# A change to a kernel

A Trainium2 kernel in raw Bass. Each change is traced through the code before it is run; then its result is given, and at the end why.

## The inputs

From the reference program:

~~~python
kernel_name = 'mk_xattn_ffn_d4_seqx_r8_8037a9'
~~~

The reference program's inputs, by name, type and shape:

~~~text
x: float32 [32, 56, 128]
ctx_768: float32 [32, 1500, 96]
mask_BxS2_bf1: bool [32, 1500]
L0_xattn_Wq: float32 [128, 128]
L0_xattn_bq: float32 [128]
L0_xattn_Wkv: float32 [256, 96]
L0_xattn_bkv: float32 [256]
L0_xattn_Wo: float32 [128, 128]
L0_xattn_bo: float32 [128]
L0_ffn_gate_w: float32 [9, 128]
L0_ffn_dyn_gate_w: float32 [8, 64, 128]
L0_ffn_dyn_up_w: float32 [8, 64, 128]
L0_ffn_dyn_down_w: float32 [8, 128, 64]
L0_ffn_sh_gate_w: float32 [1, 256, 128]
L0_ffn_sh_up_w: float32 [1, 256, 128]
L0_ffn_sh_down_w: float32 [1, 128, 256]
L1_xattn_Wq: float32 [128, 1024]
L1_xattn_Wk: float32 [96, 1024]
L1_xattn_Wv: float32 [96, 1024]
L1_xattn_Wo: float32 [1024, 128]
L1_xattn_bo: float32 [128]
L1_ffn_router_w: float32 [4, 128, 4]
L1_ffn_router_b: float32 [4, 4]
L1_ffn_ln_g: float32 [4, 4, 128]
L1_ffn_ln_b: float32 [4, 4, 128]
L1_ffn_w1: float32 [4, 4, 128, 512]
L1_ffn_b1: float32 [4, 4, 512]
L1_ffn_w2: float32 [4, 4, 512, 128]
L1_ffn_b2: float32 [4, 4, 128]
L2_xattn_Wq: float32 [128, 128]
L2_xattn_Wk: float32 [96, 128]
L2_xattn_Wv: float32 [96, 128]
L2_xattn_Wo: float32 [128, 128]
L2_ffn_Wg: float32 [8, 128]
L2_ffn_W1: float32 [8, 256, 128]
L2_ffn_W2: float32 [8, 256, 128]
L2_ffn_W3: float32 [8, 128, 256]
L3_xattn_Wq: float32 [128, 128]
L3_xattn_bq: float32 [128]
L3_xattn_Wk: float32 [96, 128]
L3_xattn_bk: float32 [128]
L3_xattn_Wv: float32 [96, 128]
L3_xattn_bv: float32 [128]
L3_ffn_weight: float32 [128, 128]
L3_ffn_bias: float32 [128]
~~~

## The kernel

This version passes the check below. Parts that the changes do not touch are left out, as marked.

~~~python
from contextlib import ExitStack
# ... lines 2 to 7 stand in the diff
ACT = mybir.ActivationFunctionType
AX = mybir.AxisListType
P = 128
D = 128
B, L = 32, 56
S, C = 1500, 96
T = B * L
NT = T // P
KT, NK = 12, 125
BANKS, BK = 3, 500
GT = KT // BANKS
CR = C + 2
CO = C + 1
PAIR = 2 * L
# ... lines 22 to 28 stand in the diff
ONLY = None
ROUND = 12582912.0
class Stage:
    def __init__(self, nc, ctx, name):
# ... lines 33 to 38 left out
    def sb(self, name, shape, dt=F32):
        return self.ctx.enter_context(self.nc.sbuf_tensor(f"{self.name}_{name}", shape, dt))
    def ps(self, name, shape):
        return self.ctx.enter_context(self.nc.psum_tensor(f"{self.name}_{name}", shape, F32))
    def sem(self, name):
        self.sems.append(self.nc.alloc_semaphore(f"{self.name}_{name}"))
        return self.sems[-1]
def chain(eng, sem):
    count = [0]
    def link(ins):
        count[0] += 1
        ins.then_inc(sem, 1)
        eng.wait_ge(sem, count[0])
    return link
def constants(nc, g):
    with ExitStack() as ctx:
        st = Stage(nc, ctx, "const")
        cleared, dved = st.sem("cleared"), st.sem("dve")
        block = ctx.enter_context(nc.Block())
        @block.vector
        def _(dve):
# ... lines 60 to 66 stand in the diff
            pool.memset(g.ident[:], 0.0).then_inc(cleared, 1)
            pool.memset(g.tri[:], 1.0).then_inc(cleared, 1)
            pool.memset(g.hm8[:], 1.0).then_inc(cleared, 1)
            pool.memset(g.hm64[:], 1.0).then_inc(cleared, 1)
# ... lines 71 to 76 left out
            pool.affine_select(out=g.ident[:], in_=g.ident[:], compare_op=ALU.not_equal, fill=1.0, base=0,
# ... lines 78 to 80 left out
            def band(tile, cols, width, n):
                pool.affine_select(out=tile, in_=tile, compare_op=ALU.is_ge, fill=0.0, base=0,
                                   pattern=[[-width, cols]], channel_multiplier=1).then_inc(cleared, 1)
                pool.wait_ge(cleared, n + 1)
                pool.affine_select(out=tile, in_=tile, compare_op=ALU.is_ge, fill=0.0, base=width - 1,
                                   pattern=[[width, cols]], channel_multiplier=-1).then_inc(cleared, 1)
            band(g.hm8[:], 16, 8, 10)
            band(g.hm64[:], 2, 64, 12)
            for tile, cols, width in picks:
                v = tile[:].rearrange("e (c w) -> e c w", w=width)
                pool.affine_select(out=v, in_=v, compare_op=ALU.is_equal, fill=0.0, base=0,
                                   pattern=[[-1, cols], [0, width]], channel_multiplier=1).then_inc(cleared, 1)
            pool.wait_ge(cleared, 17)
            pool.tensor_copy(g.pick_f0[:, 9 * 64:12 * 64].rearrange("e (c w) -> e c w", w=64),
                             g.pick_f0[:, 8 * 64:9 * 64].rearrange("e (c w) -> e c w", c=1).broadcast_to([9, 3, 64])
                             ).then_inc(cleared, 1)
            pool.wait_ge(cleared, 18)
def context_prep(nc, g, ctx_d, mask_d, ctx_t):
    with ExitStack() as ctx:
        st = Stage(nc, ctx, "cprep")
        nat = st.sb("nat", [NK, 2, KT, C])
        tr = st.sb("tr", [CO, 2, S])
        mask8, maskf = st.sb("mask8", [B, S], U8), st.sb("maskf", [B, S])
        ps = [st.ps(f"ps{n}", [P, 512]) for n in range(6)]
        loaded = [st.sem(f"loaded{n}") for n in range(2)]
        stored = [st.sem(f"stored{n}") for n in range(2)]
        mask_in, mask_done, mask_out = st.sem("mask_in"), st.sem("mask_done"), st.sem("mask_out")
        turned, kept, ones = st.sem("turned"), st.sem("kept"), st.sem("ones")
        block = ctx.enter_context(nc.Block())
        ctx_v = ctx_d.rearrange("b (p t) c -> p b (t c)", t=KT)
        @block.sync
        def _(sp):
            sp.dma_start(mask8[:], mask_d).then_inc(mask_in, 16)
            for h in range(2):
                sp.dma_start(nat[:, h, :, :].rearrange("p t c -> p (t c)"), ctx_v[:, h, :]).then_inc(loaded[h], 16)
            sp.wait_ge(mask_done, 2)
            sp.dma_start(ctx_t[:, C + 1, :], maskf[:]).then_inc(mask_out, 16)
            with sp.Fori(1, NP) as i:
                for h in range(2):
                    sp.wait_ge(turned, 6 * i - 3 + 3 * h - 0)
                    sp.dma_start(nat[:, h, :, :].rearrange("p t c -> p (t c)"),
                                 ctx_v[:, bass.ds(2 * i + h, 1), :].rearrange("p o c -> p (o c)")
                                 ).then_inc(loaded[h], 16)
            sp.wait_ge(mask_out, 16)
        @block.tensor
        def _(pe):
            def pair(i, first):
                for h in range(2):
                    pe.wait_ge(loaded[h], 16 * (i + 1))
                    for k in range(BANKS):
                        if not first:
                            pe.wait_ge(kept, 6 * i + 3 * h + k - 5)
                        for q in range(GT):
                            m = pe.transpose(ps[3 * h + k][0:C, q * NK:(q + 1) * NK], nat[:, h, k * GT + q, :],
                                             g.ident[0:NK, 0:NK])
                        m.then_inc(turned, 1)
            pair(0, True)
            with pe.Fori(1, NP) as i:
                pair(i, False)
        @block.vector
        def _(dve):
            dve.memset(tr[C:C + 1, :, :], 1.0).then_inc(ones, 1)
            dve.wait_ge(mask_in, 16)
            dve.tensor_scalar(maskf[:].rearrange("b (t p) -> b t p", t=KT),
                              mask8[:].rearrange("b (p t) -> b t p", t=KT), -1.0, None, ALU.add
                              ).then_inc(mask_done, 1)
            dve.wait_ge(mask_done, 1)
            dve.tensor_scalar(maskf[:], maskf[:], BIG, None, ALU.mult).then_inc(mask_done, 1)
            def pair(i, first):
                for h in range(2):
                    for k in range(BANKS):
                        dve.wait_ge(turned, 6 * i + 3 * h + k + 1)
                        if not first and k == 0:
                            dve.wait_ge(stored[h], 16 * i)
                        dve.tensor_copy(tr[0:C, h, k * BK:(k + 1) * BK], ps[3 * h + k][0:C, 0:BK]).then_inc(kept, 1)
            pair(0, True)
            with dve.Fori(1, NP) as i:
                pair(i, False)
        @block.scalar
        def _(act):
            act.wait_ge(ones, 1)
            with act.Fori(0, NP) as i:
                for h in range(2):
                    act.wait_ge(kept, 6 * i + 3 * h + 3)
                    act.dma_start(ctx_t[bass.ds(2 * i + h, 1), 0:CO, :].rearrange("o r s -> (o r) s"), tr[:, h, :]
                                  ).then_inc(stored[h], 16)
            for h in range(2):
                act.wait_ge(stored[h], 16 * NP)
def renorm(nc, g, name, base, addt=None, scale=None, raw_t=None, norm=True):
    with ExitStack() as ctx:
        st = Stage(nc, ctx, name)
        xc, sq = g.xn, st.sb("sq", [P, NT, D])
        mu, var, rstd = st.sb("mu", [P, NT]), st.sb("var", [P, NT]), st.sb("rstd", [P, NT])
        psa = [st.ps(f"psa{n}", [P, 4, P]) for n in range(4)]
        psb = [st.ps(f"psb{n}", [P, 4, P]) for n in range(4)]
        turned, based, raw_turned, dved = st.sem("turned"), st.sem("based"), st.sem("raw_turned"), st.sem("dved")
        raw_kept, powed, back, varred, normed = (st.sem(x) for x in ("raw_kept", "powed", "back", "varred", "normed"))
        kept = st.sem("kept")
        groups = [(n, 4 * n, min(4 * n + 4, NT)) for n in range(4)]
        block = ctx.enter_context(nc.Block())
        def bc(x, a, b):
            return x[:, a:b].rearrange("p (t o) -> p t o", o=1).broadcast_to([P, b - a, D])
        @block.tensor
        def _(pe):
            for n, a, b in groups if addt is not None else ():
                for t in range(a, b):
                    m = pe.transpose(psa[n][:, t - a, :], addt[:, t * P:(t + 1) * P], g.ident[:])
                m.then_inc(turned, 1)
# ... lines 189 to 194 left out
            for n, a, b in groups if norm else ():
                pe.wait_ge(normed, n + 1)
# ... lines 197 to 202 left out
        def _(dve):
            link = chain(dve, dved)
            for n, a, b in groups:
# ... lines 206 to 208 left out
                if addt is not None:
                    dve.wait_ge(turned, n + 1)
                    dve.tensor_tensor(v, v, psa[n][:, 0:b - a, :], ALU.add).then_inc(based, 1)
                    dve.wait_ge(based, n + 1)
                if norm:
# ... lines 214 to 218 left out
                    dve.tensor_scalar(var[:, a:b], var[:, a:b], 1.0 / D, EPS, ALU.mult, ALU.add).then_inc(varred, 1)
            for n, a, b in groups if norm else ():
                dve.wait_ge(powed, n + 1)
                dve.tensor_tensor(g.xn[:, a:b, :], xc[:, a:b, :], bc(rstd, a, b), ALU.mult).then_inc(normed, 1)
        @block.gpsimd
        def _(pool):
            for n, a, b in groups if norm else ():
                pool.wait_ge(varred, n + 1)
                pool.tensor_tensor(rstd[:, a:b], var[:, a:b], g.half[:, a:b], ALU.pow).then_inc(powed, 1)
        @block.scalar
        def _(act):
            for n, a, b in groups if raw_t is not None else ():
                act.wait_ge(raw_turned, n + 1)
                act.activation(raw_t[:, a * P:b * P].rearrange("p (t c) -> p t c", c=P), psb[n][:, 0:b - a, :],
                               ACT.Copy).then_inc(raw_kept, 1)
            for n, a, b in groups if norm else ():
                act.wait_ge(back, n + 1)
                act.activation(g.xnt[:, a * P:b * P].rearrange("p (t c) -> p t c", c=P), psb[n][:, 0:b - a, :],
                               ACT.Copy).then_inc(kept, 1)
def attention(nc, g, name, ctx_d, ctx_t, heads, kc, scale, loads, turns, masked, q_bias, o_bias, mask_row, vo_direct):
    hc = heads // kc
    with ExitStack() as outer:
        so = Stage(nc, outer, name)
        a_w = so.sb("a", [P, heads, CR])
        vo = so.sb("vo", [CO, heads, D])
        cb = so.sb("cb", [CR, heads])
        ob = so.sb("ob", [P, 1])
        with ExitStack() as ctx:
# ... lines 247 to 249 left out
            ps = [st.ps(f"ps{n}", [P, 512]) for n in range(8)]
            cleared, loaded, made, kept, mixed = (st.sem(x) for x in ("cleared", "loaded", "made", "kept", "masked"))
# ... lines 252 to 275 left out
            def _(sp):
                sp.wait_ge(cleared, len(clears))
                for t, f, src in moves:
                    with nc.allow_non_contiguous_dma(reason="biases as columns"):
                        sp.dma_start(f(t), src).then_inc(loaded, 16)
                sp.wait_ge(loaded, 16 * len(moves))
            @block.tensor
            def _(pe):
                pe.wait_ge(loaded, 16 * len(moves))
                for n, (lhs, rhs, rows, cols, _, _) in enumerate(jobs):
                    if n >= 8:
                        pe.wait_ge(kept, n - 7)
                    if n == nturn:
                        pe.wait_ge(mixed, 1 if vo_direct else 2)
                    if rhs is None:
                        src = lhs()
# ... lines 292 to 297 left out
            def _(dve):
# ... lines 299 to 303 left out
                for n, (_, _, rows, cols, dst, sc) in enumerate(jobs):
                    if n == nturn:
                        dve.wait_ge(kept, nturn) if nturn else None
                        dve.wait_ge(loaded, 16 * len(moves))
                        for q, (dst_w, src_w, w) in enumerate(((wkm, "wkT", CR), (wvm, "wvT", CO))):
# ... lines 309 to 312 left out
                            if heads == 1:
                                ins = dve.tensor_copy(d4, s4)
                            else:
                                m4 = hm[:, 0:hc].rearrange("p (k h c) -> p k h c", k=1, c=1)
                                ins = dve.tensor_tensor(d4, s4.broadcast_to([P, kc, hc, w]),
                                                        m4.broadcast_to([P, kc, hc, w]), ALU.mult)
                            ins.then_inc(mixed, 1)
                    dve.wait_ge(made, n + 1)
                    out, src = dst(), ps[n % 8][0:rows, 0:cols]
# ... lines 322 to 394 stand in the diff
                    n = nq * i + q
                    if not isinstance(n, int) or n > 0:
                        pe.wait_ge(q_kept, n)
# ... lines 398 to 424 stand in the diff
                        if later(i, u, 0):
                            pe.wait_ge(*((kept_dve, 2 * v) if k == 0 else (kept_act, v)))
                    else:
# ... lines 428 to 462 stand in the diff
                    if live(i, u, 0):
                        scores(i, u)
                    if live(i, u, 1):
                        turn(i, u - 1, 0)
                        turn(i, u - 1, 1)
                    if (u - 4) % nu == nu - 1 and live(i, u, 4):
                        project(i + (u - 4) // nu)
                    if live(i, u, 3):
                        o_turn(i, u - 3)
                    if live(i, u, 0) and u == nu - 1:
                        for q in range(nq):
# ... lines 474 to 478 left out
                for q in range(nq):
                    queries(0, q)
                steps(pe, step)
            @block.vector
            def _(dve):
# ... lines 484 to 522 stand in the diff
                        maxima(i, u)
                    if live(i, u, 1):
                        keep(i, u - 1, 0)
                        keep(i, u - 1, 1)
                    if live(i, u, 0) and u == nu - 1:
# ... lines 528 to 567 stand in the diff
                        exps(i, u)
                    if (u - 4) % nu == nu - 1 and live(i, u, 4):
                        out(i + (u - 4) // nu)
                    if live(i, u, 3):
                        o_keep(i, u - 3)
                    if live(i, u, 1):
                        keep(i, u - 1)
                steps(act, step)
def head_rows(x, part):
    if len(x.shape) == 2:
        return x.rearrange("(h k d) c -> k h d c", h=HEADS, k=2)[part]
    return x.rearrange("(h k d) -> k h d", h=HEADS, k=2)[part]
# ... lines 580 to 583 left out
def logits(nc, g, name, xt, experts, w_dram, b_dram, w_turned, out):
    with ExitStack() as ctx:
        st = Stage(nc, ctx, name)
        raw, w, bias = st.sb("raw", [16, D]), st.sb("w", [D, experts]), st.sb("bias", [1, experts])
        psw, psl = st.ps("psw", [P, 512]), st.ps("psl", [P, NT, experts])
        loaded, turned, kept, made, done = (st.sem(x) for x in ("loaded", "turned", "kept", "made", "done"))
        n_in = 1 + (b_dram is not None)
        block = ctx.enter_context(nc.Block())
        @block.sync
        def _(sp):
            if b_dram is not None:
                sp.dma_start(bias[:], b_dram.rearrange("(o e) -> o e", o=1)).then_inc(loaded, 16)
            sp.dma_start(w[:] if w_turned else raw[0:experts, :], w_dram).then_inc(loaded, 16)
            sp.wait_ge(loaded, 16 * n_in)
        @block.tensor
        def _(pe):
            pe.wait_ge(loaded, 16 * n_in)
            if not w_turned:
                pe.transpose(psw[:, 0:experts], raw[0:experts, :], g.ident[0:experts, 0:experts]).then_inc(turned, 1)
                pe.wait_ge(kept, 1)
# ... lines 604 to 609 left out
        def _(dve):
            if not w_turned:
                dve.wait_ge(turned, 1)
                dve.tensor_copy(w[:], psw[:, 0:experts]).then_inc(kept, 1)
            dve.wait_ge(made, 1)
            dve.tensor_copy(out, psl[:, :, :]).then_inc(done, 1)
def turn_weights(nc, g, name, experts, src, dst):
    with ExitStack() as ctx:
        st = Stage(nc, ctx, name)
        ps = [st.ps(f"ps{n}", [P, 512]) for n in range(4)]
        made, kept = st.sem("made"), st.sem("kept")
        block = ctx.enter_context(nc.Block())
        @block.tensor
        def _(pe):
            for n in range(4):
                for t in range(4 * n, min(4 * n + 4, NT)):
                    m = pe.transpose(ps[n][0:experts, (t % 4) * P:(t % 4 + 1) * P], src[:, t, :], g.ident[:])
                m.then_inc(made, 1)
        @block.vector
        def _(dve):
            for n in range(4):
                a, b = 512 * n, min(512 * n + 512, T)
                dve.wait_ge(made, n + 1)
                dve.tensor_copy(dst[0:experts, a:b], ps[n][0:experts, 0:b - a]).then_inc(kept, 1)
def route_mixer(nc, g, full, gw):
    with ExitStack() as ctx:
        st = Stage(nc, ctx, "mixer")
# ... lines 637 to 643 left out
        ps = st.ps("ps", [P, 512])
        pst = st.ps("pst", [P, 512])
        dved, asked, exped, masked, counted = (st.sem(x) for x in ("dved", "asked", "exped", "masked", "counted"))
        block = ctx.enter_context(nc.Block())
# ... lines 648 to 666 left out
            def link(ins):
                done[0] += 1
                ins.then_inc(dved, 1)
                dve.wait_ge(dved, done[0])
# ... lines 671 to 731 left out
        def _(act):
            for n, tile in enumerate(exps):
                act.wait_ge(asked, n + 1)
                act.activation(tile, tile, ACT.Exp).then_inc(exped, 1)
        @block.tensor
        def _(pe):
            pe.wait_ge(masked, 1)
            m = mask[:].rearrange("p t e -> p (t e)")
            pe.matmul(ps[:, 0:NT * 8], g.tri[:], m, start=True, stop=True)
            pe.matmul(pst[:, 0:NT * 8], g.ones[:], m, start=True, stop=True).then_inc(counted, 1)
def route_top2(nc, g, name, lg, experts, of_probs, w, wsum):
    with ExitStack() as ctx:
        st = Stage(nc, ctx, name)
# ... lines 745 to 748 left out
        dved, asked, exped = st.sem("dved"), st.sem("asked"), st.sem("exped")
        block = ctx.enter_context(nc.Block())
# ... lines 751 to 786 left out
        def _(act):
            act.wait_ge(asked, 1)
            t = v[:, :, 0:experts if of_probs else 2]
            act.activation(t, t, ACT.Exp).then_inc(exped, 1)
def gated_mlp(nc, g, name, packs, up_srcs, down_srcs, pick, experts, gwt):
    with ExitStack() as outer:
        so = Stage(nc, outer, name)
        wg, wu, wd = (so.sb(n, [P, packs, D]) for n in ("wg", "wu", "wd"))
        with ExitStack() as ctx:
            st = Stage(nc, ctx, name + "w")
            raw = [st.sb(f"raw{n}", [P, packs, D]) for n in range(2)] + [st.sb("raw2", [P, packs * P])]
            ps = [st.ps(f"ps{n}", [P, 512]) for n in range(8)]
            loaded, made, kept = st.sem("loaded"), st.sem("made"), st.sem("kept")
# ... lines 800 to 804 left out
            def _(sp):
                for w, k, n, src in up_srcs:
                    sp.dma_start(raw[w][:, k:k + n, :], src.rearrange("(k p) d -> p k d", p=P)).then_inc(loaded, 16)
                for k, n, src in down_srcs:
                    sp.dma_start(raw[2][:, k * P:(k + n) * P].rearrange("d (e i) -> d e i", e=src.shape[0]),
                                 src.rearrange("e d i -> d e i")).then_inc(loaded, 16)
                sp.wait_ge(loaded, 16 * n_in)
            @block.tensor
            def _(pe):
                pe.wait_ge(loaded, 16 * n_in)
                for n, (src, _) in enumerate(jobs):
                    if n >= 8:
                        pe.wait_ge(kept, n - 7)
                    pe.transpose(ps[n % 8][:, 0:P], src, g.ident[:]).then_inc(made, 1)
            @block.vector
            def _(dve):
                for n, (_, dst) in enumerate(jobs):
                    dve.wait_ge(made, n + 1)
                    dve.tensor_copy(dst, ps[n % 8][:, 0:P]).then_inc(kept, 1)
        with ExitStack() as ctx:
# ... lines 825 to 828 left out
            gated, made, silued, upped, weighted, added, kept = (st.sem(x) for x in (
# ... lines 830 to 890 left out
def moe_layer(nc, g, name, w1_d, w2_d, b1_d, b2_d, lg_d, lb_d, gwt):
    with ExitStack() as ctx:
        st = Stage(nc, ctx, name)
# ... lines 894 to 897 left out
        loaded, scaled, upped, gelued, summed, spread_, wkept, yed, added = (st.sem(x) for x in (
            "loaded", "scaled", "upped", "gelued", "summed", "spread", "wkept", "yed", "added"))
        half = st.sem("half")
        block = ctx.enter_context(nc.Block())
        @block.sync
        def _(sp):
            sp.dma_start(w1[:].rearrange("h e k f -> h e (k f)"), w1_d.rearrange("e h f -> h e f")).then_inc(loaded, 16)
            with nc.allow_non_contiguous_dma(reason="vectors as columns"):
                sp.dma_start(b1[:], b1_d.rearrange("e (k p) -> p e k", p=P)).then_inc(loaded, 16)
                for t, src in ((b2, b2_d), (lng, lg_d), (lnb, lb_d)):
                    sp.dma_start(t[:], src.rearrange("e h -> h e")).then_inc(loaded, 16)
            sp.dma_start(w2[:].rearrange("p e k h -> p (e k) h"), w2_d.rearrange("e (k p) h -> p (e k) h", p=P)
                         ).then_inc(loaded, 16)
            sp.wait_ge(loaded, 96)
# ... lines 912 to 988 left out
def mx_linear(nc, g, w_d, b_d):
    with ExitStack() as ctx:
        st = Stage(nc, ctx, "mx")
# ... lines 992 to 994 left out
        turned, kept, made, done = st.sem("turned"), st.sem("kept"), st.sem("made"), st.sem("done")
        ps = [st.ps(f"ps{n}", [P, 512]) for n in range(8)]
        t = [st.sb(f"t{n}", [P, NT, D]) for n in range(4)]
        sc, rs = st.sb("sc", [P, NT * 4]), st.sb("rs", [P, NT * 4])
        block = ctx.enter_context(nc.Block())
        @block.sync
        def _(sp):
            sp.dma_start(w[:, 0, :], w_d).then_inc(loaded, 16)
            with nc.allow_non_contiguous_dma(reason="bias as a column"):
                sp.dma_start(b[:], col(b_d)).then_inc(loaded, 16)
            sp.wait_ge(loaded, 32)
        @block.vector
        def _(dve):
# ... lines 1008 to 1036 left out
            for n in range(4):
                a, e = 512 * n, min(512 * n + 512, T)
                dve.wait_ge(turned, n + 1)
                dve.tensor_copy(xt[:, a:e], ps[n][:, 0:e - a]).then_inc(kept, 1)
            dve.wait_ge(turned, 5)
            dve.tensor_copy(wt[:], ps[4][:, 0:P]).then_inc(kept, 1)
        @block.tensor
        def _(pe):
            pe.wait_ge(quantised, 1)
            for n in range(4):
                for q in range(4 * n, min(4 * n + 4, NT)):
                    m = pe.transpose(ps[n][:, (q % 4) * P:(q % 4 + 1) * P], g.xn[:, q, :], g.ident[:])
                m.then_inc(turned, 1)
            pe.wait_ge(quantised, 2)
            pe.transpose(ps[4][:, 0:P], w[:, 0, :], g.ident[:]).then_inc(turned, 1)
            pe.wait_ge(kept, 5)
            for c in range(NC):
                pe.matmul(ps[c][:, 0:TC], wt[:], xt[:, c * TC:(c + 1) * TC], start=True, stop=True).then_inc(made, 1)
        @block.scalar
        def _(act):
            act.wait_ge(loaded, 32)
            for c in range(NC):
                act.wait_ge(made, c + 1)
                act.activation(g.addt[:, c * TC:(c + 1) * TC], ps[c][:, 0:TC], ACT.Identity, bias=b[:, 0:1]
                               ).then_inc(done, 1)
class Globals:
    pass
def build(nc, a, out):
    with ExitStack() as ctx:
# ... lines 1066 to 1072 stand in the diff
        g.half = st.sb("half", [P, NT])
        g.zeros = st.sb("zeros", [P, 16])
        ctx_t = nc.dram_tensor("ctx_t", [B, CR, S], F32, kind="Internal").ap()
        constants(nc, g)
        with ExitStack() as c2:
            s2 = Stage(nc, c2, "load")
            loaded = s2.sem("loaded")
            with nc.Block() as block:
                @block.sync
                def _(sp):
                    sp.dma_start(g.x[:], a["x"].rearrange("b l d -> (b l) d").rearrange("(t p) d -> p t d", p=P)
                                 ).then_inc(loaded, 16)
                    sp.wait_ge(loaded, 16)
        context_prep(nc, g, a["ctx_768"], a["mask_BxS2_bf1"], ctx_t)
        renorm(nc, g, "n0", g.x)
        ctx_d = a["ctx_768"]
        def attend(name, **kw):
            attention(nc, g, name, ctx_d, ctx_t, **kw)
# ... lines 1091 to 1149 left out
                    def _(dve):
                        dve.tensor_copy(hid[:], g.xn[:]).then_inc(copied, 1)
# ... lines 1152 to 1210 left out
        with ExitStack() as c2:
            s2 = Stage(nc, c2, "store")
            stored = s2.sem("stored")
            with nc.Block() as block:
                @block.sync
                def _(sp):
                    sp.dma_start(out.rearrange("b l d -> (b l) d").rearrange("(t p) d -> p t d", p=P), g.x[:]
                                 ).then_inc(stored, 16)
                    sp.wait_ge(stored, 16)
# ... lines 1220 to 1243 left out
~~~

## The check

Each version is built for the chip and then run in the instruction-level simulator with its race detector on. The run must end, and the outputs must be finite and agree with the reference within bounds. A version can fail by a data race, a semaphore race, a deadlock, NaN or inf, wrong values, a read of memory that it has not written, or a refusal by the build. The simulator fills memory that was never written with NaN and refuses most reads of bytes that still belong to an earlier tile.

## Change 1, to the kernel above

~~~diff
--- before.py
+++ after.py
@@ -2,6 +2,7 @@
 import concourse.bass as bass
 from concourse import mybir
 F32 = mybir.dt.float32
+F32R = mybir.dt.float32r
 U8 = mybir.dt.uint8
 U32 = mybir.dt.uint32
 ALU = mybir.AluOpType
@@ -22,7 +23,7 @@
 NP = B // 2
 TC = 448
 NC = T // TC
-BIG = 3.0e38
+BIG = 1.5 * 2.0 ** 127
 EPS = 1e-5
 HEADS = 16
 CAP = 280
@@ -60,7 +61,7 @@
             link = chain(dve, dved)
             link(dve.memset(g.ones[:], 1.0))
             link(dve.memset(g.zeros[:], 0.0))
-            link(dve.memset(g.xnt[:, T:T + PAIR], 0.0))
+            link(dve.memset(g.xnt[:, T:T + 2 * PAIR], 0.0))
             link(dve.memset(g.half[:], -0.5))
         @block.gpsimd
         def _(pool):
@@ -322,73 +323,98 @@
                     if len(out.shape) == 3:
                         src = src.rearrange("p (a b) -> p a b", a=out.shape[1])
                     dve.tensor_scalar(out, src, sc, None, ALU.mult).then_inc(kept, 1)
-        rows = P if heads == HEADS else L
-        per = heads * L // rows
-        nu = 2 * per
-        total = nu * NP
+        full = heads == HEADS
+        gp = 1 if full else 2
+        ng = NP // gp
+        slots = 2 * gp
+        nu = 2 * HEADS * L // P if full else gp
+        total = nu * ng
+        tg = gp * PAIR
         hq = min(heads, TC // PAIR)
         nq = heads // hq
-        hl = heads * L
+        width = heads * L if full else P // 2
         with ExitStack() as ctx:
             st = Stage(nc, ctx, name + "m")
-            cxt = st.sb("cxt", [CR, 2, S])
-            cn = st.sb("cn", [NK, 2, KT, CO])
-            qp = st.sb("qp", [CR, 2, hl])
+            raw = st.sb("raw", [CR, slots, S])
+            cxt = st.sb("cxt", [CR, slots, 2, S], F32R)
+            cn = st.sb("cn", [NK, slots, KT, CO])
+            q32 = st.sb("q32", [CR, TC])
+            qhi, qlo = (st.sb(n, [CR, slots, width if full else P], F32R) for n in ("qhi", "qlo"))
             prob = st.sb("prob", [P, 2, S])
             prob_t = st.sb("prob_t", [NK, 2, KT, P])
             bank_max, neg_max = st.sb("bank_max", [P, 2, BANKS]), st.sb("neg_max", [P, 2])
             den, on = st.sb("den", [P, 2]), st.sb("on", [P, 2, CO])
-            on_t = st.sb("on_t", [CO, 2, hl])
+            on_t = st.sb("on_t", [CO, slots, width])
             ps_s = st.ps("ps_s", [P, BANKS, 512])
             ps_t = [st.ps(f"ps_t{n}", [P, 512]) for n in range(2)]
             ps_o, ps_r, ps_q = st.ps("ps_o", [P, 512]), st.ps("ps_r", [P, 512]), st.ps("ps_q", [P, 512])
-            ctx_in = [st.sem(f"ctx_in{h}") for h in range(2)]
-            ctxt_in = [st.sem(f"ctxt_in{h}") for h in range(2)]
+            ctx_in = [st.sem(f"ctx_in{h}") for h in range(slots)]
+            ctxt_in = [st.sem(f"ctxt_in{h}") for h in range(slots)]
+            high_made = [st.sem(f"high_made{h}") for h in range(slots)]
+            low_made = [st.sem(f"low_made{h}") for h in range(slots)]
             (ones_set, scored, bank_maxed, maxed, exped, turned, kept_dve, kept_act, summed, denned, normed,
-             o_turned, o_kept, q_made, q_kept, projected, out_kept) = (st.sem(x) for x in (
+             o_turned, o_kept, q_made, q_added, q_kept, projected, out_kept) = (st.sem(x) for x in (
                  "ones_set", "scored", "bank_maxed", "maxed", "exped", "turned", "kept_dve", "kept_act", "summed",
-                 "denned", "normed", "o_turned", "o_kept", "q_made", "q_kept", "projected", "out_kept"))
+                 "denned", "normed", "o_turned", "o_kept", "q_made", "q_added", "q_kept", "projected", "out_kept"))
             ctx_v = ctx_d.rearrange("b (p t) c -> p b t c", t=KT)
             block = ctx.enter_context(nc.Block())
-            def where(u):
+            def sequences(u):
                 u %= nu
-                return u // per, u % per, u % 2
+                return [u * slots // nu] if full else [2 * u, 2 * u + 1]
+            def first_of(u):
+                return not full or u % nu % (nu // 2) == 0
+            def used(h):
+                return (h + 1) * nu // 2 if full else h // 2 + 1
             peel = -(-4 // nu)
             behind = 1 + 3 // nu
             def steps(eng, step):
                 for i in range(peel):
                     for u in range(nu):
                         step(i, u)
-                with eng.Fori(peel, NP) as i:
+                with eng.Fori(peel, ng) as i:
                     for u in range(nu):
                         step(i, u)
                 for u in range(4):
-                    step(NP, u)
+                    step(ng, u)
             def live(i, u, lag):
                 return not isinstance(i, int) or 0 <= nu * i + u - lag < total
             def later(i, u, lag):
                 return not isinstance(i, int) or nu * i + u - lag > 0
             @block.sync
             def _(sp):
-                sp.wait_ge(ones_set, 1)
-                def load(i, h, first):
-                    if not first:
-                        sp.wait_ge(scored, BANKS * (nu * i - nu + (h + 1) * per))
-                    bi = 2 * i + h
-                    sp.dma_start(cxt[:, h, :], ctx_t[bass.ds(bi, 1), :, :].rearrange("o r s -> (o r) s")
-                                 ).then_inc(ctxt_in[h], 16)
-                    if not first:
-                        sp.wait_ge(summed, nu * i - nu + (h + 1) * per)
-                    sp.dma_start(cn[:, h, :, 0:C], ctx_v[:, bass.ds(bi, 1), :, :].rearrange("p o t c -> p (o t) c")
-                                 ).then_inc(ctx_in[h], 16)
-                for h in range(2):
-                    load(0, h, True)
-                with sp.Fori(1, NP) as i:
-                    for h in range(2):
-                        load(i, h, False)
-                for h in range(2):
-                    sp.wait_ge(ctx_in[h], 16 * NP)
-                    sp.wait_ge(ctxt_in[h], 16 * NP)
+                sp.wait_ge(ones_set, 3)
+                def load(i, first):
+                    for h in range(slots):
+                        if not first:
+                            sp.wait_ge(low_made[h], i)
+                        sp.dma_start(raw[:, h, :], ctx_t[bass.ds(slots * i + h, 1), :, :].rearrange("o r s -> (o r) s")
+                                     ).then_inc(ctxt_in[h], 16)
+                    for h in range(slots):
+                        if not first:
+                            sp.wait_ge(summed, nu * i - nu + used(h))
+                        sp.dma_start(cn[:, h, :, 0:C],
+                                     ctx_v[:, bass.ds(slots * i + h, 1), :, :].rearrange("p o t c -> p (o t) c")
+                                     ).then_inc(ctx_in[h], 16)
+                load(0, True)
+                with sp.Fori(1, ng) as i:
+                    load(i, False)
+                for h in range(slots):
+                    sp.wait_ge(ctx_in[h], 16 * ng)
+                    sp.wait_ge(ctxt_in[h], 16 * ng)
+            @block.gpsimd
+            def _(pool):
+                def split(i, first):
+                    for h in range(slots):
+                        pool.wait_ge(ctxt_in[h], 16 * (i + 1))
+                        if not first:
+                            pool.wait_ge(scored, BANKS * (nu * i - nu + used(h)))
+                        pool.tensor_copy(cxt[:, h, 0, :], raw[:, h, :]).then_inc(high_made[h], 1)
+                        pool.wait_ge(high_made[h], i + 1)
+                        pool.tensor_tensor(cxt[:, h, 1, :], raw[:, h, :], cxt[:, h, 0, :].bitcast(F32), ALU.subtract
+                                           ).then_inc(low_made[h], 1)
+                split(0, True)
+                with pool.Fori(1, ng) as i:
+                    split(i, False)
             @block.tensor
             def _(pe):
                 def queries(i, q):
@@ -398,27 +424,27 @@
                     if q == 0 and (not isinstance(i, int) or i > behind):
                         pe.wait_ge(out_kept, i - behind)
                     for h in range(hq):
-                        m = pe.matmul(ps_q[0:CR, h * PAIR:(h + 1) * PAIR], a_w[:, q * hq + h, :],
-                                      g.xnt[:, bass.ds(i * PAIR, PAIR)], start=True, stop=True)
+                        m = pe.matmul(ps_q[0:CR, h * tg:(h + 1) * tg], a_w[:, q * hq + h, :],
+                                      g.xnt[:, bass.ds(i * tg, tg)], start=True, stop=True)
                     m.then_inc(q_made, 1)
                 def scores(i, u):
-                    h, j, _ = where(u)
                     v = nu * i + u
-                    if j == 0:
-                        pe.wait_ge(ctxt_in[h], 16 * (i + 1))
-                        if h == 0:
-                            pe.wait_ge(q_kept, nq * (i + 1))
+                    for h in sequences(u) if first_of(u) else ():
+                        pe.wait_ge(low_made[h], i + 1)
+                    if u == 0:
+                        pe.wait_ge(q_kept, nq * (i + 1))
                     for k in range(BANKS):
                         if later(i, u, 0):
                             pe.wait_ge(exped, BANKS * (v - 1) + k + 1)
-                        pe.matmul(ps_s[0:rows, k, 0:BK], qp[:, h, j * rows:(j + 1) * rows],
-                                  cxt[:, h, k * BK:(k + 1) * BK], start=True, stop=True).then_inc(scored, 1)
-                def transpose(out, in_, waits):
-                    if waits and rows < P:
-                        return pe.matmul(out, in_, g.ident[0:rows, 0:rows], start=True, stop=True)
-                    return pe.transpose(out, in_, g.ident[0:rows, 0:rows])
+                        keys = slice(k * BK, (k + 1) * BK)
+                        for h in sequences(u):
+                            at = (slice(u * P - h * width, (u + 1) * P - h * width)) if full else slice(0, P)
+                            for part, w in ((qhi, 0), (qhi, 1), (qlo, 0)):
+                                m = pe.matmul(ps_s[:, k, 0:BK], part[:, h, at], cxt[:, h, w, keys],
+                                              start=(part is qhi and w == 0 and h == sequences(u)[0]),
+                                              stop=(part is qlo and h == sequences(u)[-1]))
+                        m.then_inc(scored, 1)
                 def turn(i, u, k):
-                    _, _, s = where(u)
                     v = nu * i + u
                     pe.wait_ge(exped, BANKS * v + k + 1)
                     if k < 2:
@@ -428,35 +454,37 @@
                         pe.wait_ge(kept_dve, 2 * v + 1)
                     for q in range(GT):
                         t = k * GT + q
-                        m = transpose(ps_t[(BANKS * u + k) % 2][0:NK, q * rows:(q + 1) * rows],
-                                      prob[0:rows, s, t * NK:(t + 1) * NK], q == 0)
+                        m = pe.transpose(ps_t[(BANKS * u + k) % 2][0:NK, q * P:(q + 1) * P],
+                                         prob[:, u % 2, t * NK:(t + 1) * NK], g.ident[:])
                     m.then_inc(turned, 1)
                 def sums(i, u):
-                    h, j, s = where(u)
                     v = nu * i + u
                     pe.wait_ge(kept_dve, 2 * v + 2)
                     pe.wait_ge(kept_act, v + 1)
-                    if j == 0:
+                    for h in sequences(u) if first_of(u) else ():
                         pe.wait_ge(ctx_in[h], 16 * (i + 1 + (u // nu)))
                     if later(i, u, 0):
                         pe.wait_ge(normed, v)
-                    for t in range(KT):
-                        m = pe.matmul(ps_o[0:rows, 0:CO], prob_t[:, s, t, 0:rows], cn[:, h, t, :],
-                                      start=(t == 0), stop=(t == KT - 1))
+                    hs = sequences(u)
+                    part = P // len(hs)
+                    for n, h in enumerate(hs):
+                        at = slice(n * part, (n + 1) * part)
+                        for t in range(KT):
+                            m = pe.matmul(ps_o[at, 0:CO], prob_t[:, u % 2, t, at], cn[:, h, t, :],
+                                          start=(t == 0), stop=(t == KT - 1))
                     m.then_inc(summed, 1)
                 def o_turn(i, u):
-                    _, _, s = where(u)
                     v = nu * i + u
                     pe.wait_ge(normed, v + 1)
                     if later(i, u, 0):
                         pe.wait_ge(o_kept, v)
-                    transpose(ps_r[0:CO, 0:rows], on[0:rows, s, :], True).then_inc(o_turned, 1)
+                    pe.transpose(ps_r[0:CO, 0:P], on[:, u % 2, :], g.ident[:]).then_inc(o_turned, 1)
                 def project(i):
                     pe.wait_ge(o_kept, nu * (i + 1))
                     n = nq * (i + behind + 1)
-                    pe.wait_ge(q_kept, min(n, nq * (NP + 1)) if isinstance(i, int) else n)
+                    pe.wait_ge(q_kept, min(n, nq * (ng + 1)) if isinstance(i, int) else n)
                     for h in range(heads):
-                        m = pe.matmul(ps_q[:, 0:PAIR], vo[:, h, :], on_t[:, :, h * L:(h + 1) * L],
+                        m = pe.matmul(ps_q[:, 0:tg], vo[:, h, :], on_t[:, :, h * L:(h + 1) * L],
                                       start=(h == 0), stop=(h == heads - 1))
                     m.then_inc(projected, 1)
                 def step(i, u):
@@ -484,39 +512,54 @@
                 def queries(i):
                     for q in range(nq):
                         n = nq * i + q
+                        src = ps_q[0:CR, 0:hq * tg].rearrange("p (h b l) -> p b h l", h=hq, b=slots)
+                        mid = q32[:, 0:hq * tg].rearrange("p (b h l) -> p b h l", b=slots, h=hq)
+                        bias = cb[:, q * hq:(q + 1) * hq].rearrange("p (b h l) -> p b h l", b=1, l=1)
                         dve.wait_ge(q_made, n + 1)
-                        src = ps_q[0:CR, 0:hq * PAIR].rearrange("p (h b l) -> p b h l", h=hq, b=2)
-                        dst = qp[:, :, q * hq * L:(q + 1) * hq * L].rearrange("p b (h l) -> p b h l", h=hq)
-                        bias = cb[:, q * hq:(q + 1) * hq].rearrange("p (b h l) -> p b h l", b=1, l=1)
-                        dve.tensor_tensor(dst, src, bias.broadcast_to([CR, 2, hq, L]), ALU.add).then_inc(q_kept, 1)
+                        dve.tensor_tensor(mid, src, bias.broadcast_to([CR, slots, hq, L]), ALU.add
+                                          ).then_inc(q_added, 1)
+                        if full:
+                            cols = slice(q * hq * L, (q + 1) * hq * L)
+                            views = [(qhi[:, :, cols], qlo[:, :, cols], q32[:, 0:hq * tg].rearrange(
+                                "p (b c) -> p b c", b=slots))]
+                        else:
+                            views = [tuple(x[:, h::2, P // 2 * h:P // 2 * h + L] for x in (qhi, qlo)) +
+                                     (q32[:, 0:tg].rearrange("p (b c) -> p b c", b=slots)[:, h::2, :],)
+                                     for h in range(2)]
+                        dve.wait_ge(q_added, (1 + len(views)) * n + 1)
+                        for hi, _, x in views:
+                            dve.tensor_copy(hi, x).then_inc(q_added, 1)
+                        dve.wait_ge(q_added, (1 + len(views)) * (n + 1))
+                        for m, (hi, lo, x) in enumerate(views):
+                            ins = dve.tensor_tensor(lo, x, hi.bitcast(F32), ALU.subtract)
+                        ins.then_inc(q_kept, 1)
                 def maxima(i, u):
-                    _, _, s = where(u)
+                    s = u % 2
                     v = nu * i + u
                     for k in range(BANKS):
                         dve.wait_ge(scored, BANKS * v + k + 1)
-                        dve.tensor_reduce(bank_max[0:rows, s, k:k + 1], ps_s[0:rows, k, 0:BK], AX.X, ALU.max
+                        dve.tensor_reduce(bank_max[:, s, k:k + 1], ps_s[:, k, 0:BK], AX.X, ALU.max
                                           ).then_inc(bank_maxed, 1)
                     dve.wait_ge(bank_maxed, BANKS * (v + 1))
-                    dve.tensor_reduce(neg_max[0:rows, s:s + 1], bank_max[0:rows, s, :], AX.X, ALU.max, negate=True
+                    dve.tensor_reduce(neg_max[:, s:s + 1], bank_max[:, s, :], AX.X, ALU.max, negate=True
                                       ).then_inc(maxed, 1)
                 def keep(i, u, k):
-                    _, _, s = where(u)
                     v = nu * i + u
                     dve.wait_ge(turned, BANKS * v + k + 1)
                     if later(i, u, 1):
                         dve.wait_ge(summed, v - 1)
-                    dve.tensor_copy(prob_t[:, s, k * GT:(k + 1) * GT, 0:rows],
-                                    ps_t[(BANKS * u + k) % 2][0:NK, 0:GT * rows].rearrange("p (t r) -> p t r", t=GT)
+                    dve.tensor_copy(prob_t[:, u % 2, k * GT:(k + 1) * GT, :],
+                                    ps_t[(BANKS * u + k) % 2][0:NK, :].rearrange("p (t r) -> p t r", t=GT)
                                     ).then_inc(kept_dve, 1)
                 def normalise(i, u):
-                    _, _, s = where(u)
+                    s = u % 2
                     v = nu * i + u
                     dve.wait_ge(summed, v + 1)
-                    dve.reciprocal(den[0:rows, s:s + 1], ps_o[0:rows, C:CO]).then_inc(denned, 1)
+                    dve.reciprocal(den[:, s:s + 1], ps_o[:, C:CO]).then_inc(denned, 1)
                     dve.wait_ge(denned, v + 1)
                     if later(i, u, 1):
                         dve.wait_ge(o_turned, v - 1)
-                    dve.tensor_scalar(on[0:rows, s, :], ps_o[0:rows, 0:CO], den[0:rows, s:s + 1], None, ALU.mult
+                    dve.tensor_scalar(on[:, s, :], ps_o[:, 0:CO], den[:, s:s + 1], None, ALU.mult
                                       ).then_inc(normed, 1)
                 def step(i, u):
                     if live(i, u, 0):
@@ -528,40 +571,42 @@
                         queries(i + 1)
                     if live(i, u, 2):
                         normalise(i, u - 2)
+                dve.memset(qhi[:].bitcast(F32), 0.0).then_inc(ones_set, 1)
+                dve.memset(qlo[:].bitcast(F32), 0.0).then_inc(ones_set, 1)
                 dve.memset(cn[:, :, :, C:CO], 1.0).then_inc(ones_set, 1)
+                dve.wait_ge(ones_set, 2)
                 queries(0)
                 steps(dve, step)
             @block.scalar
             def _(act):
                 def exps(i, u):
-                    _, _, s = where(u)
+                    s = u % 2
                     v = nu * i + u
                     act.wait_ge(maxed, v + 1)
                     if later(i, u, 1):
                         act.wait_ge(turned, BANKS * (v - 1))
                     for k in range(BANKS):
-                        act.activation(prob[0:rows, s, k * BK:(k + 1) * BK], ps_s[0:rows, k, 0:BK], ACT.Exp,
-                                       bias=neg_max[0:rows, s:s + 1]).then_inc(exped, 1)
+                        act.activation(prob[:, s, k * BK:(k + 1) * BK], ps_s[:, k, 0:BK], ACT.Exp,
+                                       bias=neg_max[:, s:s + 1]).then_inc(exped, 1)
                 def keep(i, u):
-                    _, _, s = where(u)
                     v = nu * i + u
                     act.wait_ge(turned, BANKS * (v + 1))
                     if later(i, u, 1):
                         act.wait_ge(summed, v - 1)
-                    act.activation(prob_t[:, s, 2 * GT:KT, 0:rows],
-                                   ps_t[(BANKS * u + 2) % 2][0:NK, 0:GT * rows].rearrange("p (t r) -> p t r", t=GT),
+                    act.activation(prob_t[:, u % 2, 2 * GT:KT, :],
+                                   ps_t[(BANKS * u + 2) % 2][0:NK, :].rearrange("p (t r) -> p t r", t=GT),
                                    ACT.Copy).then_inc(kept_act, 1)
                 def o_keep(i, u):
-                    h, j, _ = where(u)
                     v = nu * i + u
                     act.wait_ge(o_turned, v + 1)
-                    if j == 0 and h == 0 and (not isinstance(i, int) or v > 0):
+                    if u % nu == 0 and (not isinstance(i, int) or v > 0):
                         act.wait_ge(projected, i + u // nu)
-                    act.activation(on_t[:, h, j * rows:(j + 1) * rows], ps_r[0:CO, 0:rows], ACT.Copy
+                    flat = on_t[:].rearrange("p b c -> p (b c)")
+                    act.activation(flat[:, u % nu * P:(u % nu + 1) * P], ps_r[0:CO, 0:P], ACT.Copy
                                    ).then_inc(o_kept, 1)
                 def out(i):
                     act.wait_ge(projected, i + 1)
-                    act.activation(g.addt[:, bass.ds(i * PAIR, PAIR)], ps_q[:, 0:PAIR], ACT.Identity,
+                    act.activation(g.addt[:, bass.ds(i * tg, tg)], ps_q[:, 0:tg], ACT.Identity,
                                    bias=ob[:, 0:1]).then_inc(out_kept, 1)
                 def step(i, u):
                     if live(i, u, 0):
@@ -1066,7 +1111,7 @@
         st = Stage(nc, ctx, "g")
         g = Globals()
         g.x, g.xn = st.sb("x", [P, NT, D]), st.sb("xn", [P, NT, D])
-        g.xnt, g.addt = st.sb("xnt", [D, T + PAIR]), st.sb("addt", [D, T])
+        g.xnt, g.addt = st.sb("xnt", [D, T + 2 * PAIR]), st.sb("addt", [D, T])
         g.ident, g.ones, g.tri = st.sb("ident", [P, P]), st.sb("ones", [P, P]), st.sb("tri", [P, P])
         g.hm8, g.hm64, g.iota8 = st.sb("hm8", [P, 16]), st.sb("hm64", [P, 2]), st.sb("iota8", [P, 8])
         g.pick_f0, g.pick_f1, g.pick_f2 = st.sb("pick_f0", [9, 768]), st.sb("pick_f1", [4, 512]), st.sb("pick_f2", [8, 2048])
~~~

### Trace

1. Hunks in order.
- `F32R` is added; `BIG` becomes 1.5·2^127 (mask row of `ctx_t`).
- The zeroed tail of `g.xnt` grows from 112 to 224 columns; the last hunk sizes the tensor to match.
- Attention shapes: `slots`, `ng`, `nu`, `tg`, `width`. New buffers `raw`, `cxt` (F32R, high and low), `q32`, `qhi`, `qlo`; new semaphores `high_made`, `low_made`, `q_added`.
- `sp` loads `raw` instead of `cxt`; a new gpsimd block splits it.
- PE: scores become three or six accumulating matmuls, transposes are full 128 rows, `sums` is split by partition halves.
- DVE: queries split to high and low; `ones_set` now counts 3. ACT: full rows, flat `on_t`.

2. Shapes. Full (16 heads): gp 1, slots 2, nu = 2·16·56/128 = 14, ng 16, tg 112, hq 4, nq 4, width 896. Otherwise: gp 2, slots 4, nu 2, ng 8, tg 224, width 64. The second set fits only heads = 1: `on_t[:, :, h * L:(h + 1) * L]` with width 64 holds one head. The call sites are left out; `if heads == 1` in the printed code points to that case.

3. Space, heads 1, bytes per partition: `raw` 24000, `cxt` 48000, `cn` 4·12·97·4 = 18624, `q32` 1792, `qhi`+`qlo` 4096, `prob` 12000, `prob_t` 12288, `on_t` 1024, `on` 776: about 122600. Printed globals (x, xn, xnt, addt 29568, three squares 1536, picks 13312) give about 44400. The sum is near 167 KB against the Trainium skill's roughly 208 KiB usable. The full case is smaller. PSUM is 3+2+3 = 8 banks, unchanged.

4. `g.xnt` tail. The last `queries(i + 1)` is i+1 = ng, reading columns 1792 to 1792+tg. For tg 224 that ends at 2016 = T + 2·PAIR, all zeroed by the widened memset.

5. Query layout, heads 1. `src` is (h=1, b=4, l=56); `mid` is q32's 224 columns as (b h l). Views: h=0 puts slots 0,2 in columns 0:56; h=1 puts slots 1,3 in 64:120. Are columns 56:64 and the opposite half of each slot written? `dve.memset(qhi[:].bitcast(F32), 0.0)` and its `qlo` twin cover them, and `dve.wait_ge(ones_set, 2)` precedes `queries(0)`. The third increment, cn's memset, is behind them in the same FIFO queue, so 2 means those two. `sp` waits for 3.

6. `q_added`, heads 1, two views: n=0 add gives 1, wait 1; two copies give 3, wait 3. n=1: wait 4, then 6. Full: one view, waits 2n+1 and 2n+2. Each wait equals the increments issued so far. May the next add overwrite `q32` under the subtract? It waits for `q_made` n+1, and PE issues that group after `pe.wait_ge(q_kept, n)`, which the last subtract raises. With two views the first subtract carries no increment; the VectorE queue is strict FIFO and the second is judged to finish after it. A visibility lag on VectorE shows on a read directly behind a write; nothing reads `qlo` until PE has seen the last subtract's completion.

7. Overwriting `qhi` while scores read it: DVE calls `queries(i + 1)` at u = nu-1 after `maxima(i, u)`, which waited for `scored` BANKS·(v+1), hence all scores of trip i. That closes the hazard.

8. Split on gpsimd. Trip 0: `ctxt_in[h]` 16, copy, `high_made` 1, wait 1, subtract, `low_made` 1. Trip 1: `sp` waits `low_made[h]` ≥ 1 before rewriting `raw`; pool waits `ctxt_in` 32 and `scored` 3·used(h). Heads 1: used = 1,1,2,2, matching slots 2u and 2u+1; full: 7 and 14. So `cxt` is rewritten only after its last reader. The operands are SBUF only, which GpSimd may touch. PE waits `low_made[h]` ≥ i+1 at each slot's first unit.

9. Deadlock? `sp` issues all raw loads of trip i, then cn loads waiting for `summed` of trip i-1. Heads 1: summed of unit (i-1,1) comes at step (i,1), preceded by scores (i,0) and (i,1). Those need `low_made` i+1, fed by raw loads already issued ahead of the cn waits. Then scores (i+1,0) at step (i+1,0) needs raw of trip i+1, which `sp` reaches after that summed. The chain moves. In the last trip, `project(ng-1)` caps its `q_kept` wait at nq·(ng+1), the exact total. The waits of `project`, `out` and `o_keep` keep their form, and nu stays 2 or 14 as before.

10. Scores. Start is set only for `qhi`, w=0, first sequence; stop on `qlo` of the last. All six write the same 128 rows and one 500-column bank, so bits cleared once then add. For slot 0, rows 64:120 get zero weights, so a row sums only its own sequence. Mask times zero is −0, with no infinity in it. −1.5·2^127 has two significant bits, so its high part is exact, its low part 0, and it stays below the fp32 maximum.

11. Precision. Dropping `qlo`·low loses the product of two rounding residues. The Trainium skill does not say how many mantissa bits float32r keeps; high plus low is a standard compensation and looks accurate enough. If the copy did not round, low would be 0 and accuracy would fall, which remains a risk.

12. `sums`, heads 1: `ps_o[at, 0:CO]` with halves 0:64 and 64:128. Each start clears only its written quadrants by the Trainium skill's zero-region rule, so the second group leaves the first intact. Start partitions 0 and 64 are legal column tiles. All 128 rows are written before `reciprocal`; idle rows score 0, sum to 1500, and stay finite.

13. `on_t` flat column u·128: heads 1 puts slot 2u in the first 64 and 2u+1 in the next, matching [4, 64]. Full: 14·128 = 1792 = 2·896. Project takes [97, 4, 56] = 224 = tg, and `out` writes i·224; 8 trips cover 1792.

14. Transposes are now 128 rows against the full identity; `ps_t` takes 4·128 = 512 columns, one bank. Parity `u % 2` survives negative u since nu is even.

15. Build legality of F32R: matmul operands `part` and `cxt` are both F32R, the memsets go through a bitcast, moving size is 500. A builder rule on unrounded producers of `qhi` cannot be seen.

16. Forecast: no fault was found. The riskiest new access is pool's rewrite of `cxt` under the scores, closed by `pool.wait_ge(scored, BANKS * (nu * i - nu + used(h)))`. What remains is float32r acceptance and its rounding. A pass is expected.

Verdict before the run: it passes the check (chance of passing: 75 in 100).

### Result

The version passed the check.

## Why change 1 passed

A near version deadlocked:

~~~text
DeadlockException: Deadlock detected!
simulate(): machine quiescent with 17 timeline(s) still parked — deadlock:
  core 0 I-16971: parked on SemWait { wait: SyncWait { sync_type: semaphore, id: 105, ant_name: Some("a3m_ctxt_in1"), wait_mode: sem_ge_imm, wait_value: Some(32), wait_reg: None }, receive_overhead_ns: 12 }
  core 0 I-17460: parked on SemWait { wait: SyncWait { sync_type: semaphore, id: 109, ant_name: Some("a3m_scored"), wait_mode: sem_ge_imm, wait_value: Some(7), wait_reg: None }, receive_overhead_ns: 7 }
[cut]
~~~

From that version to this one (the hunks that bear on the fault; 9 others are left out):

~~~diff
--- before.py
+++ after.py
@@ -403,23 +384,36 @@
             def _(sp):
                 sp.wait_ge(ones_set, 3)
-                def load(i, h, first):
-                    if not first:
-                        sp.wait_ge(scored, BANKS * (nu * i - nu + used(h)))
-                    bi = slots * i + h
-                    sp.dma_start(cxt[:, h, :, :].bitcast(F32),
-                                 ctx_t[bass.ds(bi, 1), :, :, :].rearrange("o w r s -> r (o w) s")
-                                 ).then_inc(ctxt_in[h], 16)
-                    if not first:
-                        sp.wait_ge(summed, nu * i - nu + used(h))
-                    sp.dma_start(cn[:, h, :, 0:C], ctx_v[:, bass.ds(bi, 1), :, :].rearrange("p o t c -> p (o t) c")
-                                 ).then_inc(ctx_in[h], 16)
-                for h in range(slots):
-                    load(0, h, True)
+                def load(i, first):
+                    for h in range(slots):
+                        if not first:
+                            sp.wait_ge(low_made[h], i)
+                        sp.dma_start(raw[:, h, :], ctx_t[bass.ds(slots * i + h, 1), :, :].rearrange("o r s -> (o r) s")
+                                     ).then_inc(ctxt_in[h], 16)
+                    for h in range(slots):
+                        if not first:
+                            sp.wait_ge(summed, nu * i - nu + used(h))
+                        sp.dma_start(cn[:, h, :, 0:C],
+                                     ctx_v[:, bass.ds(slots * i + h, 1), :, :].rearrange("p o t c -> p (o t) c")
+                                     ).then_inc(ctx_in[h], 16)
+                load(0, True)
                 with sp.Fori(1, ng) as i:
-                    for h in range(slots):
-                        load(i, h, False)
+                    load(i, False)
                 for h in range(slots):
                     sp.wait_ge(ctx_in[h], 16 * ng)
                     sp.wait_ge(ctxt_in[h], 16 * ng)
+            @block.gpsimd
+            def _(pool):
+                def split(i, first):
+                    for h in range(slots):
+                        pool.wait_ge(ctxt_in[h], 16 * (i + 1))
+                        if not first:
+                            pool.wait_ge(scored, BANKS * (nu * i - nu + used(h)))
+                        pool.tensor_copy(cxt[:, h, 0, :], raw[:, h, :]).then_inc(high_made[h], 1)
+                        pool.wait_ge(high_made[h], i + 1)
+                        pool.tensor_tensor(cxt[:, h, 1, :], raw[:, h, :], cxt[:, h, 0, :].bitcast(F32), ALU.subtract
+                                           ).then_inc(low_made[h], 1)
+                split(0, True)
+                with pool.Fori(1, ng) as i:
+                    split(i, False)
             @block.tensor
             def _(pe):
@@ -437,5 +431,5 @@
                     v = nu * i + u
                     for h in sequences(u) if first_of(u) else ():
-                        pe.wait_ge(ctxt_in[h], 16 * (i + 1))
+                        pe.wait_ge(low_made[h], i + 1)
                     if u == 0:
                         pe.wait_ge(q_kept, nq * (i + 1))
~~~

The weakest place was the load order on `sp` in the call with `slots` 4 and `nu` 2. In the near version `load(i, h, first)` issued slot h's `cxt`, waited for `summed`, issued its `cn`, and only then turned to slot h+1. In trip 1 slot 0 waits `summed` ≥ 2·1 − 2 + 1 = 1, ahead of slot 1's `cxt`. PE's `scores(1, 0)` waits for both slots 0 and 1, and stands before the `sums` of unit 0 in PE's order (that call is not printed, but `normalise(i, u - 2)` has the same lag, and the message below leaves no other order). So PE waits for a load that `sp` holds behind PE's own later sum.

The message fits. `a3m_ctxt_in1` ≥ 32 is 16·(1+1). `a3m_scored` ≥ 7 is 3·2 + 0 + 1, `maxima` at v = 2. The line for `sp` is cut, but of its waits ahead of slot 1's `cxt` in trip 1 only `summed` ≥ 1 can be unmet: the `scored` targets there are 3, and the vector queue, parked at 7, had already seen 6. So unit 0's sum had not run while PE stood in `scores(1, 0)`.

Here `load(i, first)` issues every `raw` load of a trip before any `summed` wait of that trip. Those loads wait only for `low_made[h]`, raised by `split`, whose `scored` targets (3, 3, 6, 6 in trip 1) belong to units scored before v = 2. The rule is from code and message: an in-order queue must not hold a load behind a result that needs it.

The trace in hindsight. The forecast was right. Step 9 decided it: "fed by raw loads already issued ahead of the cn waits" is the exact order whose absence parked the near version. Step 9's place for `sums`, at lag 2, rests on left-out lines; the near version's message agrees with it. Step 2's heads = 1 is inferred from `width` 64, and 7 = 3·2 + 1 together with 32 = 16·2 fits `nu` 2, not 14. The result settles, for the checker only, the doubts of steps 11 and 15 on float32r rounding and on acceptance of its producers; on a chip both are not run.

To carry over. When a change makes one compute unit wait for several loaded slots, list the issuing queue's waits between those loads, and check that none needs a result the consumer produces only after that unit.
